# A change to a kernel

A Trainium2 kernel in raw Bass. Each change is traced through the code before it is run; then its result is given, and at the end why.

## The inputs

From the reference program:

~~~python
kernel_name = 'mk_macaron_d1_jaxref_r4_230e6f'
~~~

The reference program's inputs, by name, type and shape:

~~~text
L0_attn_X: float32 [1, 4096, 256]
L0_attn_Wq: float32 [256, 256]
L0_attn_Wk: float32 [256, 256]
L0_attn_Wv: float32 [256, 256]
L0_attn_Wo: float32 [256, 256]
L0_attn_We: float32 [32, 256]
L0_ffn_w_gate: float32 [704, 256]
L0_ffn_w_up: float32 [704, 256]
L0_ffn_w_down: float32 [256, 704]
~~~

## The kernel

This version passes the check below. Parts that the changes do not touch are left out, as marked.

~~~python
from contextlib import ExitStack, contextmanager
import numpy as np
import concourse.bass as bass
from concourse import mybir
F32 = mybir.dt.float32
F32R = mybir.dt.float32r
I32 = mybir.dt.int32
ALU = mybir.AluOpType
ACT = mybir.ActivationFunctionType
AX = mybir.AxisListType
P = 128
T = 4096
# ... lines 13 to 18 left out
I = 704
# ... lines 20 to 71 left out
def weights_phase(nc, sem, weights, ident, x_all, x_in, stats, out_w):
    wg, wu, wd, wq, wk, wv, wo, we = weights
    with ExitStack() as ctx:
# ... lines 75 to 95 left out
        X_LOADS = 4
        x_loaded, w_loaded, pad_ready = [sem(f"x_loaded{n}") for n in range(X_LOADS)], [sem(f"w_loaded{n}") for n in range(8)], sem("pad_ready")
# ... lines 98 to 100 left out
        LOADS = [3, 1, 1, 1, 1, 1, 1, 1]
# ... lines 102 to 123 left out
        with nc.Block() as block:
            @block.sync
            def _(sp):
                gate_up = raw[0][:, :].rearrange("p (t d) -> p t d", d=D)
                rest = I - (GT - 1) * P
                sp.dma_start(gate_up[:, 0:GT - 1, :], wg[0:(GT - 1) * P, :].rearrange("(t p) d -> p t d", p=P)).then_inc(w_loaded[0], 16)
                sp.dma_start(gate_up[0:rest, GT - 1, :], wg[(GT - 1) * P:I, :]).then_inc(w_loaded[0], 16)
                sp.dma_start(gate_up[rest:P, GT - 1, :], wu[0:P - rest, :]).then_inc(w_loaded[0], 16)
                sp.dma_start(raw[1][:, :].rearrange("p (t d) -> p t d", d=D), wu[P - rest:I, :].rearrange("(t p) d -> p t d", p=P)).then_inc(w_loaded[1], 16)
                sp.dma_start(raw[2][:, :].rearrange("p (r i) -> p r i", r=KD)[:, :, 0:I], wd.rearrange("(r p) i -> p r i", p=P)).then_inc(w_loaded[2], 16)
# ... lines 134 to 139 left out
                pool.memset(ident[:, :], 0.0).then_inc(ident_ready, 1)
                pool.wait_ge(ident_ready, 1)
                pool.affine_select(out=ident[:, :], in_=ident[:, :], compare_op=ALU.not_equal, fill=1.0,
                                   base=0, pattern=[[-1, P]], channel_multiplier=1).then_inc(ident_ready, 1)
                pool.memset(raw[2][:, :].rearrange("p (r i) -> p r i", r=KD)[:, :, I:IP], 0.0).then_inc(pad_ready, 1)
                pool.memset(around[:, 0:1], -MAGIC).then_inc(pad_ready, 1)
                pool.memset(around[:, 1:2], MAGIC).then_inc(pad_ready, 1)
                for name in ("e_hi", "e_lo"):
                    pool.memset(out_w[name][:, :, DE:P].bitcast(F32), 0.0).then_inc(pad_ready, 1)
                for m in range(2):
                    pool.wait_ge(step_ready, m + 1)
                    pool.tensor_tensor(xn[m][:, :], xn[m][:, :], step[m], ALU.add).then_inc(back_chain, 1)
                    pool.wait_ge(back_chain, 2 * m + 1)
                    pool.tensor_tensor(xn[m][:, :], xn[m][:, :], step[m], ALU.subtract).then_inc(back_chain, 1)
                    pool.wait_ge(back_chain, 2 * m + 2)
                    pool.tensor_tensor(blocks_of(raw[m][:, :]), blocks_of(xn[m][:, :]), spread(scale[m], NB[m]), ALU.mult).then_inc(w_back, 1)
                pool.wait_ge(step_ready, 4)
                pool.tensor_tensor(xn[2][:, RIGHT], xn[2][:, RIGHT], step_sb[2][:, RIGHT], ALU.add).then_inc(back_chain, 1)
                pool.wait_ge(back_chain, 5)
                pool.tensor_tensor(xn[2][:, RIGHT], xn[2][:, RIGHT], step_sb[2][:, RIGHT], ALU.subtract).then_inc(back_chain, 1)
                pool.wait_ge(back_chain, 6)
                pool.tensor_tensor(blocks_of(raw[2][:, RIGHT]), blocks_of(xn[2][:, RIGHT]), spread(right_scale, IP // BLK), ALU.mult).then_inc(down_back, 1)
            @block.vector
            def _(dve):
                chain = Chain(dve, front_chain)
                chain(dve.memset(exponent, EXPONENT))
                def split(u):
                    dve.wait_ge(w_hi_ready, u + 1)
                    dve.tensor_tensor(units[u][4], turned(u), units[u][3].bitcast(F32), ALU.subtract).then_inc(w_lo_ready, 1)
                def front(m):
                    dve.wait_ge(w_loaded[m], 16 * LOADS[m])
                    if m == 2:
                        dve.wait_ge(pad_ready, 1)
                    chain(dve.tensor_reduce(amax[m], blocks_of(raw[m][:, :]), AX.X, ALU.max, apply_absolute_value=True))
                    chain(dve.tensor_scalar(scale[m], amax[m], 1.0 / 6.0, 1e-12, ALU.mult, ALU.max))
                    chain(dve.reciprocal(inv[m], scale[m]))
                    chain(dve.scalar_tensor_tensor(out=blocks_of(xn[m][:, :]), in0=spread(inv[m], NB[m]), scalar=ABOVE, in1=blocks_of(raw[m][:, :]),
                                                   op0=ALU.mult, op1=ALU.mult))
                    dve.tensor_tensor(step_sb[m][:, :].bitcast(I32), xn[m][:, :].bitcast(I32), exponent.to_broadcast([P, WIDTH[m]]),
                                      ALU.bitwise_and).then_inc(power_ready, 1)
                def statistics(c):
                    dve.wait_ge(x_loaded[c], 16)
                    for t in range(c * TT // X_LOADS, (c + 1) * TT // X_LOADS):
                        dve.bn_stats(stats[:, t, :], x_all[:, t, :]).then_inc(x_stats, 1)
                front(0)
                for u in range(0, 2):
                    split(u)
                front(1)
                for u in range(2, 4):
                    split(u)
                front(2)
                split(4)
                statistics(0)
                dve.wait_ge(step_ready, 3)
                dve.tensor_tensor(xn[2][:, LEFT], xn[2][:, LEFT], step[2][:, LEFT], ALU.add).then_inc(down_chain, 1)
                dve.wait_ge(down_chain, 1)
                dve.tensor_tensor(xn[2][:, LEFT], xn[2][:, LEFT], step[2][:, LEFT], ALU.subtract).then_inc(down_chain, 1)
                dve.wait_ge(down_chain, 2)
                dve.tensor_tensor(blocks_of(raw[2][:, LEFT]), blocks_of(xn[2][:, LEFT]), spread(scale_sb[2][:, 0:IP // BLK], IP // BLK), ALU.mult).then_inc(down_back, 1)
                for u in range(5, 9):
                    split(u)
                for c in range(1, X_LOADS):
                    statistics(c)
                for u in range(9, 11):
                    split(u)
                dve.wait_ge(x_stats, TT)
            @block.tensor
            def _(pe):
                pe.wait_ge(ident_ready, 2)
                for u, (m, turns, *_) in enumerate(units):
                    if m < 2:
                        pe.wait_ge(w_back, m + 1)
                    elif m == 2:
                        pe.wait_ge(down_back, 2)
                    else:
                        pe.wait_ge(w_loaded[m], 16)
                    if u >= 2:
                        pe.wait_ge(w_lo_ready, u - 1)
                    for src, rows, col in turns:
                        last = pe.transpose(ps[u % 2][:, col:col + rows], src, ident[0:rows, 0:rows])
# ... lines 220 to 225 stand in the diff
                def high(u):
                    act.wait_ge(w_turned, u + 1)
                    act.activation(units[u][3], turned(u), ACT.Copy).then_inc(w_hi_ready, 1)
                def rounder(m):
                    act.wait_ge(power_ready, m + 1)
                    act.activation(step[m], step_sb[m][:, :], ACT.Relu, scale=MAGIC, bias=around[:, 0:1]).then_inc(above_ready, 1)
                    act.wait_ge(above_ready, m + 1)
                    act.activation(step[m], step[m], ACT.Identity, bias=around[:, 1:2]).then_inc(step_ready, 1)
                for u in range(0, 2):
                    high(u)
                act.wait_ge(pad_ready, 3)
                rounder(0)
                for u in range(2, 4):
                    high(u)
                rounder(1)
                for u in range(4, 5):
                    high(u)
                act.wait_ge(power_ready, 3)
                act.activation(step[2][:, LEFT], step_sb[2][:, LEFT], ACT.Relu, scale=MAGIC, bias=around[:, 0:1]).then_inc(above_ready, 1)
                act.wait_ge(above_ready, 3)
                act.activation(step[2][:, LEFT], step[2][:, LEFT], ACT.Identity, bias=around[:, 1:2]).then_inc(step_ready, 1)
                act.activation(step_sb[2][:, RIGHT], step_sb[2][:, RIGHT], ACT.Relu, scale=MAGIC, bias=around[:, 0:1]).then_inc(above_ready, 1)
                act.wait_ge(above_ready, 4)
                act.activation(step_sb[2][:, RIGHT], step_sb[2][:, RIGHT], ACT.Identity, bias=around[:, 1:2]).then_inc(step_ready, 1)
                for u in range(5, 11):
                    high(u)
def norm_scales(dve, link, norm, var_ready, root_ready, sign):
    stats, mean, var, tmp, rstd, root = norm
    me, mo = stats[:, :, 1], stats[:, :, 4]
    link(dve.tensor_tensor(mean, me, mo, ALU.add))
    link(dve.tensor_tensor(tmp, me, mo, ALU.subtract))
    link(dve.scalar_tensor_tensor(out=tmp, in0=tmp, scalar=0.25, in1=tmp, op0=ALU.mult, op1=ALU.mult))
    link(dve.scalar_tensor_tensor(out=var, in0=stats[:, :, 2], scalar=EPS * D, in1=stats[:, :, 5], op0=ALU.add, op1=ALU.add))
    dve.scalar_tensor_tensor(out=var, in0=var, scalar=1.0 / D, in1=tmp, op0=ALU.mult, op1=ALU.add).then_inc(var_ready, 1)
    link(dve.tensor_scalar(mean, mean, 0.5 * sign, None, ALU.mult))
    dve.wait_ge(var_ready, 1)
    dve.wait_ge(root_ready, 1)
    link(dve.reciprocal(rstd, root))
    link(dve.scalar_tensor_tensor(out=tmp, in0=rstd, scalar=-0.5, in1=rstd, op0=ALU.mult, op1=ALU.mult))
    link(dve.tensor_tensor(tmp, tmp, var, ALU.mult))
    return dve.scalar_tensor_tensor(out=rstd, in0=tmp, scalar=1.5, in1=rstd, op0=ALU.add, op1=ALU.mult)
JOINT_STEPS = 4
X_LEAD = 4
def ffn_phase(nc, sem, tag, x_all, norm, ident, reload, w, out, saves, x_spill):
    stats, mean, var, tmp, rstd, root = norm
    with ExitStack() as ctx:
        sb = lambda name, shape, dt=F32: ctx.enter_context(nc.sbuf_tensor(name + tag, shape, dt))
        pb = lambda name, shape: ctx.enter_context(nc.psum_tensor(name + tag, shape, F32))
        sm = lambda name: sem(name + tag)
        J, JP = D + I, D + IP
        NX, NJ = D // BLK, (D + I) // BLK
        xc, sg = sb("xc", [P, D]), sb("sg", [P, I])
        src, xn, step, dst = [[sb(f"{name}{n}", [P, width]) for n in range(2)] for name, width in [("src", J), ("xn", J), ("step", J), ("dst", JP)]]
        scale = [sb(f"scale{n}", [P, NJ]) for n in range(2)]
        around = sb("around", [P, 2])
        xt_hi, xt_lo = sb("xt_hi", [P, KD, P], F32R), sb("xt_lo", [P, KD, P], F32R)
        ht_hi, ht_lo = [[sb(f"ht_{part}{n}", [P, KI, P], F32R) for n in range(2)] for part in ("hi", "lo")]
        g_ps = pb("g_ps", [P, 3 * 512])
        ht_ps = pb("ht_ps", [P, 2, 512])
        xt_ps = pb("xt_ps", [P, 512])
        y_ps = pb("y_ps", [P, 512])
        small_ps = pb("small_ps", [P, 512])
        amax, inv = [[small_ps[:, (2 * n + i) * NJ:(2 * n + i + 1) * NJ] for n in range(2)] for i in range(2)]
        exponent = small_ps[:, 511:512].bitcast(I32)
        ht_banks = [ht_ps[:, :, :], g_ps[:, 0:2 * 512].rearrange("p (a c) -> p a c", a=2)]
        ht_view = [banks[:, :, 0:3 * P] for banks in ht_banks]
        y_banks = [y_ps[:, 0:D], xt_ps[:, 0:D]]
        three = lambda a: a[:, :, :].rearrange("p (a b) c -> p a (b c)", a=2)
        stats_ready, var_ready, root_ready, rstd_ready = sm("stats_ready"), sm("var_ready"), sm("root_ready"), sm("rstd_ready")
        norm_chain, joint_chain, pool_chain, filled = sm("norm_chain"), sm("joint_chain"), sm("pool_chain"), sm("filled")
        xc_ready, xh_ready = sm("xc_ready"), sm("xh_ready")
        mask_ready = sm("mask_ready")
        power_ready, above_ready, step_ready, q_ready, last_q = sm("power_ready"), sm("above_ready"), sm("step_ready"), sm("q_ready"), sm("last_q")
        xt_ready, xhi_ready, xlo_ready = sm("xt_ready"), sm("xhi_ready"), sm("xlo_ready")
        gu_ready, sg_ready, h_ready = sm("gu_ready"), sm("sg_ready"), sm("h_ready")
        ht_ready, hhi_ready, hlo_ready, dn_ready, x_done, stored = sm("ht_ready"), sm("hhi_ready"), sm("hlo_ready"), sm("dn_ready"), sm("x_done"), sm("stored")
        def blocks_at(t):
            return (0 if exists(t + X_LEAD) else NX), (NJ if exists(t) else NX)
        def run(eng, rounds, chains=()):
            first, last = 4, TT - 6
# ... lines 306 to 1384 left out
def macaron_kernel(nc, x, wq, wk, wv, wo, we, w_gate, w_up, w_down, out):
    with ExitStack() as ctx:
        sem = lambda name: ctx.enter_context(nc.semaphore(name))
# ... lines 1388 to 1458 left out
~~~

## The check

Each version is built for the chip and then run in the instruction-level simulator with its race detector on. The run must end, and the outputs must be finite and agree with the reference within bounds. A version can fail by a data race, a semaphore race, a deadlock, NaN or inf, wrong values, a read of memory that it has not written, or a refusal by the build. The simulator fills memory that was never written with NaN and refuses most reads of bytes that still belong to an earlier tile.

## Change 1, to the kernel above

~~~diff
--- before.py
+++ after.py
@@ -220,6 +220,7 @@
                     last.then_inc(w_turned, 1)
             @block.scalar
             def _(act):
+                act.wait_ge(w_loaded[0], 16 * LOADS[0])
                 for m, w in enumerate([wq, wk, wv, wo]):
                     act.dma_start(raw_attn[m][:, :, :], w.rearrange("(r p) d -> p r d", p=P)).then_inc(w_loaded[3 + m], 16)
                 act.dma_start(raw_e[:, :], we).then_inc(w_loaded[7], 16)
~~~

### Trace

1. The diff has one hunk. It inserts `act.wait_ge(w_loaded[0], 16 * LOADS[0])` as the first instruction printed in the scalar block of `weights_phase`, ahead of the loop that issues the loads of wq, wk, wv, wo and ahead of the load of we. It touches semaphore `w_loaded[0]` (read only) and delays `w_loaded[3]` to `w_loaded[7]`. No buffer, bank, shape or index changes.

2. Value of the wait: `LOADS = [3, 1, 1, 1, 1, 1, 1, 1]`, so the threshold is 16 * 3 = 48. The increments on `w_loaded[0]` come from the sync queue: `gate_up[:, 0:GT - 1, :]`, `gate_up[0:rest, GT - 1, :]` and `gate_up[rest:P, GT - 1, :]`, each `.then_inc(w_loaded[0], 16)`. The sum is 48, so the threshold is the full total. The Trainium skill's DMA page says only the full count means all data landed, and that an intermediate value does not identify which bytes have. Here 48 can be met only when all three have completed, so no other subset of increments satisfies it.

3. Is the semaphore also incremented by the delayed loads? The loop increments `w_loaded[3 + m]` for m = 0..3, indices 3, 4, 5, 6, and the last load increments `w_loaded[7]`. None is index 0. The wait therefore does not depend on anything behind it on the scalar queue.

4. Could the sync queue depend on the scalar engine before its three gate loads? In the sync block the printed lines start with `gate_up = ...`, `rest = ...`, then three `sp.dma_start` calls with no `wait_ge` before or between them. Nothing on that queue precedes them in this block. The destination `raw[0]` has no wait in front either. So 48 is reached independently of ACT, and the wait ends.

5. Deadlock through the delayed loads: who waits for `w_loaded[3]` to `w_loaded[7]`? The tensor block has `pe.wait_ge(w_loaded[m], 16)` for m > 2, after units of m = 0, 1, 2. By hand: unit 0 on PE needs `w_back` 1. That comes from Pool after `step_ready` 1, from ACT `rounder(0)`, which needs `power_ready` 1, from DVE `front(0)`, which itself waits `w_loaded[0]` at `16 * LOADS[0]` = 48. ACT's order is new wait, five DMA issues, `high(0)`, `high(1)`, then `rounder(0)`.

6. That order raises a question: `high(0)` waits `w_turned` 1, which needs PE unit 0, while `rounder(0)` stands after `high(0)` and `high(1)`. If unit 0 belonged to m = 0, ACT would block before its own rounding. The kernel passes, so the early units must be of another m. Splits and highs run `0..1`, then `rounder(0)`, `2..3`, `rounder(1)`, `4`, then down. This fits units 0 to 4 being m >= 3, the attention and we weights, waiting `w_loaded[3..7]`. The definition of `units` is left out, so the exact list is not printed. Step 5's assumption about unit 0 is corrected accordingly.

7. Under that order: the gate loads land, ACT passes 48, issues five DMAs, PE passes `w_loaded[m] >= 16`, transposes, `w_turned` 1, `high(0)`, `w_hi_ready` 1, `split(0)` on DVE after `front(0)`. DVE's `front(0)` needs only `w_loaded[0]` at 48 and has no ACT dependency before `power_ready`. Thus DVE reaches `split(0)` without ACT. No cycle: the only new edge is sync gate loads to ACT loads, and the sync side has no incoming edge from ACT in the printed lines.

8. Do the delayed loads create a race? Destinations `raw_attn[m]` and `raw_e` are read by PE transposes behind `w_loaded[m]` 16; a later start does not weaken that. Could an omitted reader or writer have relied on early issue? Pool's memsets printed hit `ident`, the pad of `raw[2]`, `around` and `e_hi`/`e_lo`, not these buffers. Lines 134 to 139, left out, hold the rest of the sync block and the start of the Pool block; x loads there count on `x_loaded`, consumed by DVE with its own wait.

9. Clearing: would `w_loaded[0]` be decremented or cleared while ACT waits? No printed line in this phase clears it; DVE merely waits on the same total. Two waiters at one final value do not disturb each other, because `wait_ge` does not consume. ACT is legal as a waiter: it already uses `act.wait_ge(pad_ready, 3)`.

10. Weighing: the change adds one ordering edge whose source is unconditional, with an exact total of 48. The riskiest new access is the delayed `raw_attn` load, closed by `pe.wait_ge(w_loaded[m], 16)`. The effect is time only. The forecast is a pass.

Verdict before the run: it passes the check (chance of passing: 96 in 100).

### Result

The version passed the check. It also gave the right result on a Trainium2 chip.

## Why change 1 passed

A near version failed with a semaphore race:

~~~text
SemaphoreRace: Activation (I-269) waits for semaphore $109 w_loaded0 >= 16, which can be met by SP (I-52) (incremented it to 16) and also by SP (I-54) (incremented it to 48): on hardware the wait may pass after either.
~~~

From that version to this one:

~~~diff
--- before.py
+++ after.py
@@ -221,5 +221,5 @@
             @block.scalar
             def _(act):
-                act.wait_ge(w_loaded[0], 16)
+                act.wait_ge(w_loaded[0], 16 * LOADS[0])
                 for m, w in enumerate([wq, wk, wv, wo]):
                     act.dma_start(raw_attn[m][:, :, :], w.rearrange("(r p) d -> p r d", p=P)).then_inc(w_loaded[3 + m], 16)
~~~

The risk is the threshold. Three sync-queue loads increment `w_loaded[0]` by 16 each, and `LOADS = [3, 1, 1, 1, 1, 1, 1, 1]` makes `act.wait_ge(w_loaded[0], 16 * LOADS[0])` wait for 48, the whole total. The wait can be met only when all three have completed, so one state satisfies it.

The near version waited for 16. Its message says that wait "can be met by SP (I-52) (incremented it to 16) and also by SP (I-54) (incremented it to 48)". The only differing line is the threshold. The rule comes from the message, and the Trainium skill's DMA page agrees: DMAs in flight that share one semaphore can fill an intermediate count between them, so only the full count proves that the data landed.

The added edge closes no cycle. No wait is printed ahead of those three loads in the sync block, and the delayed loads raise only `w_loaded[3 + m]` and `w_loaded[7]`. DVE's `front(0)` waits for the same 48. PE still reads the delayed weights behind `pe.wait_ge(w_loaded[m], 16)`, where each semaphore has one load. The chip run gave the right result.

The trace in hindsight. The forecast was right. Step 2 decided it: 16 * 3 = 48, the sum of all increments; step 4 then showed that the sync side needs nothing from ACT. Step 5 is false in "after units of m = 0, 1, 2" and in "unit 0 on PE needs `w_back` 1": ACT runs `high(0)` before `rounder(0)`, so with m = 0 or 1 it would block for ever; m = 2 fails alike through `down_back`, so unit 0 has m of 3 or more. Step 6 corrects this, but its placing of units 0 to 4 is an inference, as the definition of `units` is left out. The result settles that no left-out line turns the new edge into a cycle.

To carry over. When a wait is added on a semaphore that several DMAs increment, compare its threshold with the sum of their increments, leaving out those ordered after the wait or after the increments that it counts, and check that the queue issuing them waits, before it issues them, for nothing behind the new wait.
